# A change to a kernel

A Trainium2 kernel in raw Bass. Each change is traced through the code before it is run; then its result is given, and at the end why.

## The inputs

The reference program's inputs, by name, type and shape:

~~~text
x: float32 [16, 256, 256]
ctx_1024: float32 [16, 120, 256]
L0_attn_norm1_w: float32 [256]
L0_attn_norm2_w: float32 [256]
L0_attn_conv_w: float32 [256, 4]
L0_attn_conv_b: float32 [256]
L0_attn_wq: float32 [256, 256]
L0_attn_wk: float32 [256, 256]
L0_attn_wv: float32 [256, 256]
L0_attn_wb: float32 [256, 16]
L0_attn_wa: float32 [256, 16]
L0_attn_wo: float32 [256, 256]
L0_attn_wg: float32 [256, 691]
L0_attn_wu: float32 [256, 691]
L0_attn_wd: float32 [691, 256]
L0_xattn_Wq: float32 [256, 256]
L0_xattn_bq: float32 [256]
L0_xattn_Wk: float32 [256, 256]
L0_xattn_bk: float32 [256]
L0_xattn_Wv: float32 [256, 256]
L0_xattn_bv: float32 [256]
L0_xattn_Wo: float32 [256, 256]
L0_xattn_bo: float32 [256]
L0_ffn_Wr: float32 [256, 8]
L0_ffn_br: float32 [8]
L0_ffn_W1: float32 [8, 256, 1024]
L0_ffn_b1: float32 [8, 1024]
L0_ffn_W2: float32 [8, 1024, 512]
L0_ffn_b2: float32 [8, 512]
L0_ffn_W3: float32 [8, 512, 256]
L0_ffn_b3: float32 [8, 256]
~~~

## The kernel

This version passes the check below. Parts that the changes do not touch are left out, as marked.

~~~python
import math
from contextlib import ExitStack
from functools import partial
import concourse.bass as bass
from concourse import mybir
F32 = mybir.dt.float32
I32 = mybir.dt.int32
U32 = mybir.dt.uint32
ALU = mybir.AluOpType
ACT = mybir.ActivationFunctionType
AX = mybir.AxisListType.X
P = 128
NB, T, D = 16, 256, 256
G = D // P
J = T // P
JB, TB = J, P
R, Q, V = 8, 4, 4
CHUNKS = TB // R
H, HD = 16, 16
KC = 4
INNER = int(D * 2.7)
IC = -(-INNER // P)
# ... lines 23 to 28 left out
REGION = NTOK + P
# ... lines 30 to 36 left out
def pipeline(eng, count, depth, body, base=0, after=0, between={}):
    first = depth - 1 + (0 if base >= 2 else 2)
    def at(step):
        items = [base + step - d if 0 <= step - d < count else None for d in range(depth)]
        body(*(None if n is None else (n, n % 2, n // 2) for n in items))
    def looped(i, c):
        c += base
        return i * 2 + c, c % 2, i + c // 2
    loops = (count - first - after) // 2
    for step in range(first):
        at(step)
    with eng.Fori(0, loops) as i:
        for u in range(2):
            body(*(looped(i, first + u - d) for d in range(depth)))
    for step in range(first + 2 * loops, count + depth - 1):
        at(step)
        between.get(step, lambda: None)()
# ... lines 54 to 62 left out
def scan_state(arena, sem):
    s = {n: shaped(arena(math.prod(dims)), dims) for n, dims in (
        ("q", (2, TB, HD)), ("k", (2, TB, HD)),
        ("vo", (2, HD, TB)),
        ("gate", (JB, 2, 2, TB)),
        ("nab", (JB, 2, TB)),
        ("S", (2, R, HD, HD)),
        ("kn", (2, R, HD)),
        ("sk", (2, V, HD, HD + 1)),
        ("w", (2, HD)), ("outer", (2, HD, HD)), ("so", (2, Q, HD, HD)))}
# ... lines 73 to 77 left out
def next_keys(nc, s, jb, t, u, n):
    nc.vector.tensor_tensor(s["kn"][:, :, u:u + n], s["k"][:, :, bass.ds(t, n)],
                            s["nab"][:, jb, :, bass.ds(t, n)].rearrange("p h (t o) -> p h t o", o=1).to_broadcast([P, 2, n, HD]),
                            ALU.mult).then_inc(s["kn_done"], 1)
def next_values(nc, s, jb, vo, t, u, n):
    nc.vector.tensor_tensor(s["sk"][:, :, u:u + n, :, HD], vo[:, :, :, bass.ds(t, n)].rearrange("p h d t -> p h t d"),
                            s["gate"][:, jb, :, 0, bass.ds(t, n)].rearrange("p h (t o) -> p h t o", o=1).to_broadcast([P, 2, n, HD]),
# ... lines 85 to 88 left out
def scan_step(nc, dve, s, jb, vo, c, u, last=False):
# ... lines 90 to 93 left out
    keys = jb * (2 * CHUNKS - 1) + c * 2
    values = jb * (4 * CHUNKS - 1) + c * 4
    before, now = s["S"][:, :, (u - 1) % R], s["S"][:, :, u]
    for h in range(2):
        dve.wait_ge(s["S_done"], n(h))
        if h == 0 and u % 4 == 0:
            dve.wait_ge(s["kn_done"], keys + (1 if u or first else 0))
        nc.vector.tensor_tensor(s["sk"][:, h, u % V, :, 0:HD], before[:, h], s["kn"][:, h, u:u + 1].to_broadcast([P, HD, HD]),
                                ALU.mult).then_inc(s["sk_done"], 1)
    for h in range(2):
        dve.wait_ge(s["sk_done"], n(h))
        if h == 0 and u % 2 == 0:
            dve.wait_ge(s["v_done"], values + (max(u // 2, 1) if first else u // 2))
        nc.vector.tensor_reduce(s["w"][:, h], s["sk"][:, h, u % V], AX, ALU.add).then_inc(s["w_done"], 1)
    for h in range(2):
        dve.wait_ge(s["w_done"], n(h))
        nc.vector.tensor_tensor(s["outer"][:, h], s["w"][:, h].rearrange("p (v o) -> p v o", o=1).to_broadcast([P, HD, HD]),
                                s["k"][:, h, bass.ds(t, 1)].to_broadcast([P, HD, HD]), ALU.mult).then_inc(s["outer_done"], 1)
# ... lines 112 to 115 left out
    for h in range(2):
# ... lines 117 to 119 left out
        nc.vector.scalar_tensor_tensor(now[:, h], before[:, h], s["gate"][:, jb, h, 1, bass.ds(t, 1)], s["outer"][:, h],
                                       ALU.mult, ALU.add).then_inc(s["S_done"], 1)
def scan_chunk(nc, dve, s, jb, vo, c, last=False):
    for u in range(R):
        scan_step(nc, dve, s, jb, vo, c, u, last)
def read_out(nc, pool, s, jb, vo, c, z, h):
# ... lines 126 to 131 left out
    nc.gpsimd.tensor_tensor(x, s["S"][:, h, z * Q:(z + 1) * Q],
                            s["q"][:, h, now].rearrange("p t (o d) -> p t o d", o=1).to_broadcast([P, Q, HD, HD]),
                            ALU.mult).then_inc(s["S_read"][h], 1)
    pool.wait_ge(s["S_read"][h], done + 3)
    for f, half in enumerate((8, 4, 2)):
        nc.gpsimd.tensor_tensor(x[:, :, :, 0:half], x[:, :, :, 0:half], x[:, :, :, half:2 * half], ALU.add).then_inc(s["o_fold"][h], 1)
# ... lines 138 to 140 left out
def store_o(sp, s, k, jb, vo):
    for h in range(2):
        sp.wait_ge(s["o_done"][h], 1 + (jb + 1) * (TB // Q))
        sp.dma_start(k["o"][jb, h * (NB // 4):(h + 1) * (NB // 4)].rearrange("m g q (h d) t -> (m g q h) d t", d=HD), vo[:, h]).then_inc(s["o_out"], 16)
def front_and_scan(nc, sem, w, k, s, arena):
    ident = k["ident"]
    with ExitStack() as ctx:
# ... lines 148 to 160 left out
        taps = wkv[:].rearrange("p (c g f) -> p c g f", c=KC, g=G)
        xc = sb("xc", [P, 2, G, 2, TB])
        st = sb("st", [P, 3, G, 2 * TB])
        bst = sb("bst", [48, 2, TB])
        raw_q, raw_k, vo = (sb(n, [P, 2, HD, TB]) for n in ("raw_q", "raw_k", "vo"))
        values = [vo, s["vo"]]
        squares = shaped(arena(HD * TB), (HD, TB))
        lens, roots, rn = shaped(arena(4 * TB), (2, 2, TB)), sb("roots", [P, 2, 2, TB]), sb("rn", [P, 2, 2, TB])
        alpha_bias, len_eps = sb("alpha_bias", [P, 1]), sb("len_eps", [P, 1])
        wk, wv = (wkv[:, i * G * D:(i + 1) * G * D].rearrange("p (g n) -> p g n", g=G) for i in range(2))
        bk, bkp = sb("bk", [P, G]), sb("bkp", [P, G, 2])
        bv, ones = sb("bv", [1, D]), sb("ones", [1, CTX])
        number, bit, parity = sb("number", [P, 1], I32), sb("bit", [P, 1], I32), sb("parity", [P, 2])
        ct, cT = sb("ct", [CTX, 2, D]), sb("cT", [P, 2, G, CTX])
        kE = shaped(arena(2 * G * 2 * CTX), (2, G, 2, CTX))
        vP = sb("vP", [CTX, 2, H // 2, 2, 2 * HD])
        pT = ps("pT", [P, G, 2, TB])
        pp = ps("pp", [P, 4, G, 2 * TB])
        pa = ps("pa", [P, G, 2 * TB])
        pc = ps("pc", [P, G, CTX])
        pk = pa[:, :, 0:CTX]
        pv = ps("pv", [P, D])
        small_in, w_in, zeroed, set_up, n1_scaled, kv_in, taps_done, parity_done, bkp_done, halo_done = (
            sem("f_" + n) for n in ("small_in", "w_in", "zeroed", "set_up", "n1_scaled", "kv_in", "taps_done", "parity_done", "bkp_done", "halo_done"))
        x_in, ct_in, kv_out = ([sem(f"f_{n}{i}") for i in range(2)] for n in ("x_in", "ct_in", "kv_out"))
        out = [sem(f"f_out_{n}") for n in "qkvg"]
        (ss_done, ms_done, rstd_done, xn_done, T_done, tail_done, xT_done, conv_done, xc_done, proj_done, evac_done) = (
            sem("f_" + n) for n in ("ss_done", "ms_done", "rstd_done", "xn_done", "T_done", "tail_done", "xT_done", "conv_done",
                                    "xc_done", "proj_done", "evac_done"))
        raw_in = {n: [sem(f"f_raw_in_{n}{h}") for h in range(2)] for n in "kqv"}
        gate_in = [sem(f"f_gate_in{h}") for h in range(2)]
        gate_done, nab_done, sq_done, fold_done, root_done, rn_done, norm_done = (
            sem("f_" + n) for n in ("gate_done", "nab_done", "sq_done", "fold_done", "root_done", "rn_done",
                                    "norm_done"))
        cT_done, cT_out, k_done, v_done, kE_done, vP_done = (
            sem("f_" + n) for n in ("cT_done", "cT_out", "k_done", "v_done", "kE_done", "vP_done"))
        M = NB // 2
        NSMALL, NW = 4, 5
        SETUPS = 12
        TAPS = KC * G
        block = ctx.enter_context(nc.Block())
        @block.sync
        def _(sp):
            def load_rows(jb):
                def load(a):
                    n, s, m = a
                    if since(n, 2):
                        sp.wait_ge(xn_done, (n - 1) * 2)
                    sp.dma_start(xt[:, s], w["x"].rearrange("(m q) (j p) f -> j m p q f", q=2, p=P)[jb, bass.ds(n - jb * M, 1)]
                                 .rearrange("m p q f -> p (m q) f")).then_inc(x_in[s], 16)
                pipeline(sp, M, 1, load, base=jb * M)
# ... lines 212 to 225 stand in the diff
            load_rows(1)
            sp.wait_ge(conv_done, 2 * M * TAPS)
            for t, name in ((wk, "Wk"), (wv, "Wv")):
                sp.dma_start(t, w["L0_xattn_" + name].rearrange("(g p) n -> p g n", p=P)).then_inc(kv_in, 16)
            def contexts(a, b, c):
                if a:
                    n, slot, m = a
                    if since(n, 2):
                        sp.wait_ge(cT_done, n - 1)
                    sp.dma_start(ct[:, slot], w["ctx_1024"][bass.ds(n, 1)].rearrange("o c f -> c (o f)")).then_inc(ct_in[slot], 16)
                if c:
                    n, slot, m = c
                    sp.wait_ge(kE_done, (n + 1) * 2 * G)
                    sp.dma_start(k["kE"][bass.ds(n, 1)].rearrange("o p x -> p (o x)"), kE[:, slot].rearrange("p g a c -> p (g a c)")).then_inc(kv_out[slot], 16)
                    sp.wait_ge(vP_done, (n + 1) * 2)
                    sp.dma_start(k["vP"][bass.ds(n, 1)].rearrange("o p x -> p (o x)"), vP[:, slot].rearrange("c h a d -> c (h a d)")).then_inc(kv_out[slot], 16)
            pipeline(sp, NB, 3, contexts)
            for h in range(2):
                load_raw(1, h)
            for i in range(2):
                sp.wait_ge(kv_out[i], 32 * (NB // 2))
            store_o(sp, s, k, 0, values[0])
            sp.wait_ge(s["o_out"], 32)
        @block.gpsimd
        def _(pool):
            nc.gpsimd.memset(wba[:], 0.0).then_inc(set_up, 1)
            nc.gpsimd.memset(ident[:], 0.0).then_inc(zeroed, 1)
            nc.gpsimd.memset(k["exponent"][:], -0.5).then_inc(set_up, 1)
            nc.gpsimd.memset(k["eps"][:, 0], D * RMS_EPS).then_inc(set_up, 1)
            nc.gpsimd.memset(k["eps"][:, 1], LN_EPS).then_inc(set_up, 1)
            nc.gpsimd.memset(xT[:], 0.0).then_inc(set_up, 1)
            nc.gpsimd.memset(alpha_bias[:], GATE_BIAS).then_inc(set_up, 1)
            nc.gpsimd.memset(len_eps[:], RMS_EPS).then_inc(set_up, 1)
            nc.gpsimd.memset(ones[:], 1.0).then_inc(set_up, 1)
            nc.gpsimd.memset(vP[:], 0.0).then_inc(set_up, 1)
            nc.gpsimd.iota(number[:], [[0, 1]], base=0, channel_multiplier=1).then_inc(set_up, 1)
            nc.gpsimd.memset(s["S"][:, :, R - 1], 0.0).then_inc(set_up, 1)
            pool.wait_ge(zeroed, 1)
            nc.gpsimd.affine_select(out=ident[:], in_=ident[:], compare_op=ALU.not_equal, fill=1.0, base=0,
                                    pattern=[[-1, P]], channel_multiplier=1).then_inc(set_up, 1)
            pool.wait_ge(set_up, SETUPS)
            def inverse_rms(a):
                if a:
                    n, slot, m = a
                    pool.wait_ge(ss_done, (n + 1) * 2)
                    nc.gpsimd.tensor_tensor(ms[:, slot], ss[:, slot], k["eps"][:, 0], ALU.add).then_inc(ms_done, 1)
                    pool.wait_ge(ms_done, n + 1)
                    nc.gpsimd.tensor_tensor(rstd[:, slot], ms[:, slot], k["exponent"][:], ALU.pow).then_inc(rstd_done, 1)
            pipeline(pool, M, 1, inverse_rms)
            for h in range(2):
                pool.sem_inc(s["S_read"][h], 2)
                pool.sem_inc(s["o_done"][h], 1)
            pool.wait_ge(norm_done, 4)
            def outputs(c):
                for z in range(R // Q):
                    for h in range(2):
                        read_out(nc, pool, s, 0, values[0], c, z, h)
            for a in range(2):
                inverse_rms((M + a, a, M // 2))
                outputs(a)
            with pool.Fori(0, M // 2 - 1) as i:
                for u in range(2):
                    inverse_rms((i * 2 + (M + 2 + u), u, i + (M // 2 + 1)))
                    outputs(i * 2 + (2 + u))
            with pool.Fori(M, CHUNKS) as c:
                outputs(c)
        @block.vector
        def _(dve):
            dve.wait_ge(set_up, SETUPS)
            nc.vector.tensor_scalar(bit[:], number[:], HD.bit_length() - 1, 1, ALU.logical_shift_right, ALU.bitwise_and).then_inc(parity_done, 1)
            dve.wait_ge(parity_done, 1)
            nc.vector.tensor_copy(parity[:, 1:2], bit[:]).then_inc(parity_done, 1)
            dve.wait_ge(parity_done, 2)
            nc.vector.tensor_scalar(parity[:, 0:1], parity[:, 1:2], -1.0, 1.0, ALU.mult, ALU.add).then_inc(parity_done, 1)
            dve.wait_ge(small_in, 16 * NSMALL)
            nc.vector.tensor_scalar(n1[:], n1[:], float(D) ** 0.5, None, ALU.mult).then_inc(n1_scaled, 1)
            def step(a, b):
                if a:
                    n, slot, m = a
                    dve.wait_ge(rstd_done, n + 1)
                    if since(n, 2):
                        dve.wait_ge(T_done, n - 1)
                    for q in range(2):
                        nc.vector.tensor_scalar(xn[:, slot, q], xt[:, slot, q], rstd[:, slot, q:q + 1], None, ALU.mult).then_inc(xn_done, 1)
                if b:
                    n, slot, m = b
                    dve.wait_ge(xT_done, (n + 1) * G)
                    if since(n, 1):
                        dve.wait_ge(xc_done, n)
                    for c in range(KC):
                        for g in range(G):
                            src = xT[:, slot, g, :, c:c + TB]
                            if c == 0:
                                ins = nc.vector.tensor_scalar(acc[:, g], src, cw[:, g, 0:1], cb[:, g:g + 1], ALU.mult, ALU.add)
                            else:
                                dve.wait_ge(conv_done, n * TAPS + ((c - 1) * G + g + 1))
                                ins = nc.vector.scalar_tensor_tensor(acc[:, g], src, cw[:, g, c:c + 1], acc[:, g], ALU.mult, ALU.add)
                            ins.then_inc(conv_done, 1)
            def lengths(jb, h):
                p = jb * 2 + h
                def gates():
# ... lines 327 to 334 stand in the diff
                    for half in (8, 4, 2, 1):
                        if half < 8:
                            dve.wait_ge(fold_done, folds)
                        dst = squares[:, 0:half] if half > 1 else lens[:, h, i:i + 1]
                        nc.vector.tensor_tensor(dst, squares[:, 0:half], squares[:, half:2 * half], ALU.add).then_inc(fold_done, 1)
# ... lines 340 to 358 stand in the diff
                nc.vector.tensor_scalar(bkp[:, g], parity[:], bk[:, g:g + 1], None, ALU.mult).then_inc(bkp_done, 1)
# ... lines 360 to 369 stand in the diff
            dve.wait_ge(nab_done, 2)
            dve.wait_ge(norm_done, 4)
            scan_start(nc, s, 0, values[0])
            scan_chunk(nc, dve, s, 0, values[0], 0)
            with dve.Fori(1, CHUNKS - 2) as c:
                scan_chunk(nc, dve, s, 0, values[0], c)
            for h in range(2):
                parts = list(lengths(1, h))
                for u in range(R):
                    scan_step(nc, dve, s, 0, values[0], CHUNKS - 2 + h, u, last=h == 1)
                    if u % 2:
                        parts.pop(0)()
            dve.wait_ge(s["S_done"], 2 + 2 * TB)
            for h in range(2):
                normalise(1, h, 0)
            for h in range(2):
                dve.wait_ge(s["S_read"][h], 2 + TB // Q)
                normalise(1, h, 1)
            for h in range(2):
                dve.wait_ge(raw_in["v"][h], 32)
            dve.wait_ge(nab_done, 4)
            dve.wait_ge(norm_done, 8)
            scan_start(nc, s, 1, values[1])
        @block.scalar
        def _(act):
            with nc.allow_non_contiguous_dma(reason="small vectors"):
                act.dma_start(n1[:], column(w["L0_attn_norm1_w"])).then_inc(small_in, 16)
                act.dma_start(cb[:], column(w["L0_attn_conv_b"])).then_inc(small_in, 16)
                for g in range(G):
                    act.dma_start(cw[:, g], w["L0_attn_conv_w"][g * P:(g + 1) * P, :]).then_inc(small_in, 16)
                act.wait_ge(small_in, 16 * NSMALL)
                for i, name in enumerate(("L0_attn_wq", "L0_attn_wk", "L0_attn_wv")):
                    act.dma_start(wqkv[:, i], w[name].rearrange("(g p) n -> p g n", p=P)).then_inc(w_in, 16)
                act.wait_ge(set_up, 1)
                act.dma_start(wba[:, :, 0:H], w["L0_attn_wb"].rearrange("(g p) n -> p g n", p=P)).then_inc(w_in, 16)
                act.dma_start(wba[:, :, 32:32 + H], w["L0_attn_wa"].rearrange("(g p) n -> p g n", p=P)).then_inc(w_in, 16)
                act.dma_start(bk[:], column(w["L0_xattn_bk"])).then_inc(small_in, 16)
                act.dma_start(bv[:], row(w["L0_xattn_bv"], 1)).then_inc(small_in, 16)
            act.wait_ge(n1_scaled, 1)
            act.wait_ge(set_up, SETUPS)
            for c in range(KC):
                for g in range(G):
                    nc.scalar.activation(taps[:, c, g], ident[:], ACT.Copy, scale=cw[:, g, c:c + 1]).then_inc(taps_done, 1)
            def step(jb, a, b, c):
                if a:
                    n, slot, m = a
                    act.wait_ge(x_in[slot], m * 16 + 16)
                    if since(n, 2):
                        act.wait_ge(T_done, n - 1)
                    for q in range(2):
                        nc.scalar.activation(xn[:, slot, q], xt[:, slot, q], ACT.Square, accum_out=ss[:, slot, q:q + 1]).then_inc(ss_done, 1)
                if c:
# ... lines 422 to 437 left out
                if c:
                    projected(jb, c, 1)
                if a:
                    n, slot, m = a
                    act.wait_ge(T_done, n + 1)
                    if since(n, 2):
                        act.wait_ge(conv_done, (n - 1) * TAPS)
                    pair = bass.ds(n - jb * M, 1)
                    if jb:
                        nc.scalar.activation(xT[:, slot, :, :, 0:KC - 1], tail[:, pair].rearrange("p m g q t -> p (m g) q t"), ACT.Copy).then_inc(halo_done, 1)
                    for g in range(G):
                        nc.scalar.activation(xT[:, slot, g, :, KC - 1:], pT[:, g], ACT.Copy, scale=n1[:, g:g + 1]).then_inc(xT_done, 1)
                        if not jb:
                            nc.scalar.activation(tail[:, pair, g].rearrange("p m q t -> p (m q) t"), pT[:, g, :, TB - KC + 1:], ACT.Copy,
                                                 scale=n1[:, g:g + 1]).then_inc(tail_done, 1)
                if c:
                    projected(jb, c, 2)
                    gates(jb, c)
            def projected(jb, c, i):
                n, slot, m = c
                act.wait_ge(proj_done, n * 4 + (i + 1))
                if since(n, 1):
                    act.wait_ge(out[i], n * 16)
                nc.scalar.activation(st[:, i], pp[:, i], ACT.Copy).then_inc(evac_done, 1)
                act.wait_ge(evac_done, n * 4 + (i + 1))
                act.dma_start(k["qkv"][jb, i, bass.ds(n - jb * M, 1)].rearrange("m g q p t -> p (m g q) t"),
                              st[:, i].rearrange("p g (q t) -> p (g q) t", q=2)).then_inc(out[i], 16)
            def gates(jb, c):
                n, slot, m = c
                act.wait_ge(proj_done, n * 4 + 4)
                if since(n, 1):
                    act.wait_ge(out[3], n * 64)
                nc.scalar.activation(bst[:].rearrange("p q t -> p (q t)"), pp[0:48, 3, 0], ACT.Copy).then_inc(evac_done, 1)
                act.wait_ge(evac_done, n * 4 + 4)
                for i in range(2):
                    for g in range(G):
                        act.dma_start(k["gates"][jb, i, bass.ds(n - jb * M, 1), g].rearrange("m q h t -> h (m q) t"),
                                      bst[32 * i + g * H // G:32 * i + (g + 1) * H // G]).then_inc(out[3], 16)
            def lengths(jb, h):
                p = jb * 2 + h
                def gates():
                    act.wait_ge(gate_in[h], 32 * (jb + 1))
                    beta, alpha = (s["gate"][:, jb, h, i] for i in range(2))
                    nc.scalar.activation(beta, beta, ACT.Sigmoid).then_inc(gate_done, 1)
                    nc.scalar.activation(alpha, alpha, ACT.Sigmoid, bias=alpha_bias[:, 0:1]).then_inc(gate_done, 1)
                def square(i):
                    name, src = (("k", raw_k), ("q", raw_q))[i]
                    act.wait_ge(raw_in[name][h], 16 * (jb + 1))
                    if p or i:
                        act.wait_ge(fold_done, (p * 2 + i) * 4)
                    nc.scalar.activation(squares[:], src[:, h], ACT.Square).then_inc(sq_done, 1)
# ... lines 489 to 501 stand in the diff
            def keys_values(a, b):
                if a:
                    n, slot, m = a
                    act.wait_ge(cT_done, n + 1)
                    if since(n, 2):
                        act.wait_ge(v_done, n - 1)
                    nc.scalar.activation(cT[:, slot], pc[:], ACT.Copy).then_inc(cT_out, 1)
                if b:
                    n, slot, m = b
                    act.wait_ge(k_done, n + 1)
                    if since(n, 2):
                        act.wait_ge(kv_out[slot], m * 32)
                    for g in range(G):
                        for p in range(2):
                            nc.scalar.activation(kE[:, slot, g, p], pk[:, g], ACT.Identity, bias=bkp[:, g, p:p + 1],
                                                 scale=parity[:, p:p + 1]).then_inc(kE_done, 1)
                    act.wait_ge(v_done, n + 1)
                    for p in range(2):
                        nc.scalar.activation(vP[:, slot, :, p, p * HD:(p + 1) * HD],
                                             pv[0:CTX].rearrange("c (h p d) -> c h p d", p=2, d=HD)[:, :, p], ACT.Copy).then_inc(vP_done, 1)
            pipeline(act, NB, 2, keys_values)
            for h in range(2):
                for part in lengths(1, h):
                    part()
        @block.tensor
        def _(pe):
            pe.wait_ge(set_up, SETUPS)
            def step(jb, a, b, c_):
                if c_:
                    projections(c_, (0, 1), jb)
                if a:
                    n, slot, m = a
                    pe.wait_ge(xn_done, (n + 1) * 2)
                    if since(n, 1):
                        pe.wait_ge(xT_done, n * G)
                        if not jb:
                            pe.wait_ge(tail_done, n * G)
                    for q in range(2):
                        for g in range(G):
                            ins = nc.tensor.transpose(pT[:, g, q], xn[:, slot, q, g * P:(g + 1) * P], ident[:])
                    ins.then_inc(T_done, 1)
                if b and jb:
                    n, slot, m = b
                    pe.wait_ge(xT_done, (n + 1) * G)
                    if isinstance(n, int) and n == M:
                        pe.wait_ge(taps_done, TAPS)
                    if isinstance(n, int) and n == M:
                        pe.wait_ge(conv_done, M * TAPS)
                    else:
                        pe.wait_ge(xc_done, M + (n - M) * G)
                    for g in range(G):
# ... lines 553 to 575 left out
            pipeline(pe, M, 3, partial(step, 0))
            pe.wait_ge(tail_done, M * G)
            pipeline(pe, M, 3, partial(step, 1), base=M)
# ... lines 579 to 604 left out
            pipeline(pe, NB, 2, keys_values)
def scan_and_post(nc, sem, w, k, s, arena):
    ident, before, ones, total = k["ident"], k["before"], k["ones"], k["total"]
    SCALE = HD ** -0.5
    M, STAGES = NB // 2, "abfcde"
# ... lines 610 to 613 left out
    with ExitStack() as ctx:
# ... lines 615 to 625 left out
        gate, prod = sb("gate", [P, 2, 2 * P]), sb("prod", [P, IC, 2 * P])
        st6, mv, ve, rs = sb("st6", [P, 2, 6]), sb("mv", [P, 2, 2]), sb("ve", [P, 2]), sb("rs", [P, 2])
        kE, vP = sb("kE", [P, 2, G, 2, CTX]), sb("vP", [CTX, 2, H // 2, 2, 2 * HD])
# ... lines 629 to 638 left out
        py = ps("py", [P, 2, D])
# ... lines 640 to 653 left out
        (x1T_done, x1T_out, xb_done, q_done, q_out, score_done, max_done, exp_done, rec_done, norm_done) = (
            sem("p_" + n) for n in ("x1T_done", "x1T_out", "xb_done", "q_done", "q_out", "score_done", "max_done", "exp_done",
                                    "rec_done", "norm_done"))
# ... lines 657 to 675 left out
        def late(jb, n):
            return n >= M if isinstance(n, int) else jb
# ... lines 678 to 693 left out
        def _(sp):
# ... lines 695 to 709 left out
            def load(jb, step):
                on, a, b, f, c, d, e = at(jb, step)
                if "d" in on:
                    if since(d, 1):
                        sp.wait_ge(pv_done, d)
                    sp.dma_start(vP[:].rearrange("c q h a d -> c q (h a d)"),
                                 k["vP"].rearrange("(m q) c x -> m c q x", q=2)[bass.ds(d - M * late(jb, d), 1)].rearrange("m c q x -> c (m q) x")).then_inc(v_in, 16)
                if "a" in on:
# ... lines 718 to 722 left out
                    sp.dma_start(oT[:].rearrange("p g (q t) -> p (g q) t", q=2),
                                 k["o"][late(jb, a), bass.ds(a - M * late(jb, a), 1)].rearrange("m g q p t -> p (m g q) t")).then_inc(o_in, 16)
                if "c" in on:
                    if since(c, 1):
                        sp.wait_ge(score_done, c * HALVES)
                    sp.dma_start(kE[:].rearrange("p q g a c -> p q (g a c)"),
                                 k["kE"].rearrange("(m q) p x -> m p q x", q=2)[bass.ds(c - M * late(jb, c), 1)].rearrange("m p q x -> p (m q) x")).then_inc(k_in, 16)
                if "a" in on:
                    if since(a, 1):
                        sp.wait_ge(xh_done, a)
                    sp.dma_start(xt[:], w["x"].rearrange("(m q) (j p) f -> j m p q f", q=2, p=P)[late(jb, a), bass.ds(a - M * late(jb, a), 1)]
# ... lines 734 to 817 left out
        def _(dve):
# ... lines 819 to 827 left out
            def gated(b, i):
# ... lines 829 to 832 left out
                nc.vector.tensor_tensor(prod[0:c, i], gu(i)[0:c, 1], gate[0:c, i % 2], ALU.mult).then_inc(prod_done, 1)
# ... lines 834 to 858 left out
            def inverse_sums(n, q):
                dve.wait_ge(exp_done, n * HALVES + 2 * (q + 1))
                if since(n, 1):
                    dve.wait_ge(norm_done, n * 2 + q - 1)
                nc.vector.reciprocal(rc[:, q], sm[:, q]).then_inc(rec_done, 1)
            def normalise(n, q):
                dve.wait_ge(rec_done, n * 2 + (q + 1))
                nc.vector.tensor_tensor(pr[:, q], pr[:, q], rc[:, q].rearrange("p (h o) -> p h o", o=1).to_broadcast([P, H, CTX]),
                                        ALU.mult).then_inc(norm_done, 1)
# ... lines 868 to 911 left out
            def step(jb, step):
# ... lines 913 to 921 left out
                if "d" in on and late(jb, d):
                    normalise(d, 1)
# ... lines 924 to 943 left out
                if "c" in on:
                    inverse_sums(c, 0)
                    if late(jb, c):
                        normalise(c, 0)
# ... lines 948 to 984 left out
        def _(act):
# ... lines 986 to 1003 left out
                                               accum_out=sm[:, x // 2, head:head + 1])
                ins.then_inc(exp_done, 1)
            def normalise(n, q):
                act.wait_ge(rec_done, n * 2 + (q + 1))
                for head in range(H):
                    ins = nc.scalar.activation(pr[:, q, head], pr[:, q, head], ACT.Copy, scale=rc[:, q, head:head + 1])
                ins.then_inc(norm_done, 1)
            def silu(b, i):
                c = width(i)
                act.wait_ge(gu_done, b * IC + (i + 1))
                if since(b, 1) or i >= 2:
                    act.wait_ge(prod_done, b * IC + (i - 1))
                nc.scalar.activation(gate[0:c, i % 2], gu(i)[0:c, 0], ACT.Silu).then_inc(gate_done, 1)
            def copied(n, done, out, used, dst, src):
                act.wait_ge(done, n + 1)
                if since(n, 1):
                    act.wait_ge(used[0], n * used[1])
                nc.scalar.activation(dst, src, ACT.Copy).then_inc(out, 1)
            def squares(a):
                act.wait_ge(h_done, a + 1)
                if since(a, 1):
                    act.wait_ge(T_done, a)
                for q in range(2):
                    nc.scalar.activation(hn[:, q], h[:, q], ACT.Square, accum_out=ss[:, q:q + 1]).then_inc(ss_done, 1)
            def normed(a):
                act.wait_ge(rstd_done, a + 1)
                for q in range(2):
                    nc.scalar.activation(hn[:, q], h[:, q], ACT.Copy, scale=rstd[:, q:q + 1]).then_inc(hn_done, 1)
            def step(jb, step):
                on, a, b, f, c, d, e = at(jb, step)
                if "c" in on:
                    copied(c, x1T_done, x1T_out, (q_done, 1), x1T[:], pT[:])
                if "d" in on:
                    probabilities(d, (0, 1))
                if "c" in on:
                    act.wait_ge(q_done, c + 1)
                    if since(c, 1):
                        act.wait_ge(score_done, c * HALVES)
                    for g in range(G):
                        nc.scalar.activation(qT[:, g], pq[:, g], ACT.Identity, bias=bq[:, g:g + 1], scale=SCALE).then_inc(q_out, 1)
                if "d" in on:
                    probabilities(d, range(2, 8))
                if "c" in on:
                    exponential(c, 0)
                    exponential(c, 1)
                if "d" in on:
                    copied(d, pv_done, pv_out, (att_done, 1), aT[:], pq[:])
                if "c" in on:
                    exponential(c, 2)
                if "b" in on:
                    act.wait_ge(xh_done, b + 1)
                    if "f" in on or since(f, 1):
# ... lines 1056 to 1061 stand in the diff
                if "b" in on:
                    silu(b, 0)
                    silu(b, 1)
                if "a" in on:
                    normed(a)
                if "b" in on:
                    silu(b, 2)
                    silu(b, 3)
                if "d" in on:
                    copied(d, x2T_done, x2T_out, (logit_done, 1), x2T[:], pT[:])
                if "b" in on:
                    silu(b, 4)
                    silu(b, 5)
                if "a" in on:
                    act.wait_ge(T_done, a + 1)
                    if "b" in on or since(b, 1):
                        act.wait_ge(gu_done, (b + 1 if "b" in on else b) * IC)
# ... lines 1079 to 1086 stand in the diff
            pe.wait_ge(w_in, 16 * NW)
            pe.wait_ge(set_up, 9)
            def transposed(dst, src, done):
                for q in range(2):
                    for g in range(G):
                        ins = nc.tensor.transpose(dst[:, g, q * P:(q + 1) * P], src[:, q, g * P:(g + 1) * P], ident[:])
                ins.then_inc(done, 1)
            def by_rows(dst, rows, wt, done):
                for q in range(2):
                    for g in range(G):
                        ins = nc.tensor.matmul(dst[:, q], rows[:, g, q * P:(q + 1) * P], wt[:, g], start=(g == 0), stop=(g == G - 1))
                ins.then_inc(done, 1)
            def gate_up(b, i):
                c = width(i)
                if i == 0:
                    pe.wait_ge(hT_done, (b + 1) * G)
                if i == 4:
                    pe.wait_ge(prod_done, b * IC + 2)
                for which, wt in enumerate((wg, wu)):
                    for g in range(G):
                        ins = nc.tensor.matmul(gu(i)[0:c, which], wt[:, g, i * P:i * P + c], hT[:, g], start=(g == 0), stop=(g == G - 1))
                ins.then_inc(gu_done, 1)
            def down(f, q):
                if q == 0:
                    pe.wait_ge(prod_done, (f + 1) * IC)
                    if since(f, 1):
                        pe.wait_ge(r_done, f)
                for i in range(IC):
                    c = width(i)
                    ins = nc.tensor.matmul(py[:, q], prod[0:c, i, q * P:(q + 1) * P], wd[0:c, i], start=(i == 0), stop=(i == IC - 1))
                ins.then_inc(down_done, 1)
            def queries(c):
                pe.wait_ge(x1T_out, c + 1)
                for go in range(G):
                    for g in range(G):
                        ins = nc.tensor.matmul(pq[:, go], wq[:, g, go * P:(go + 1) * P], x1T[:, g], start=(g == 0), stop=(g == G - 1))
                ins.then_inc(q_done, 1)
            def score(c, x):
                q = x // 2
                if x == 0:
                    pe.wait_ge(q_out, (c + 1) * G)
                    pe.wait_ge(k_in, c * 16 + 16)
                if x >= 2:
                    pe.wait_ge(exp_done, c * HALVES + (x - 1))
                for g in range(G):
                    for i in range(2):
                        group = x % 2 * 2 + i
                        rows = slice(32 * group, 32 * group + 32)
                        ins = nc.tensor.matmul(pX[:, x % 2, i, g * 2 * CTX:(g + 1) * 2 * CTX], qT[rows, g, q * P:(q + 1) * P],
                                               kE[rows, q, g].rearrange("p a c -> p (a c)"), start=True, stop=True)
                ins.then_inc(score_done, 1)
            def probabilities(d, some):
                for j in some:
                    q, x = j // 4, j % 4
                    if x == 0:
                        pe.wait_ge(norm_done, d * 2 + (q + 1))
# ... lines 1143 to 1147 left out
            def values(d):
# ... lines 1149 to 1167 left out
            def step(jb, step):
# ... lines 1169 to 1188 left out
                if "c" in on:
                    queries(c)
# ... lines 1191 to 1208 left out
                if "d" in on:
                    values(d)
# ... lines 1211 to 1248 left out
def load_expert(sp, w, k, e):
    wt, w_in = k["wt"], k["w_in"]
    C1, C2 = F1 // P, F2 // P
    at = lambda part, first, n: wt[:, e % WBUFS * WROW + WPARTS[part] + first:e % WBUFS * WROW + WPARTS[part] + first + n]
# ... lines 1253 to 1258 left out
    for i, (dst, src, c) in enumerate(pieces):
        if e * WDMAS + i:
            sp.wait_ge(w_in, 16 * (e * WDMAS + i))
        sp.dma_start(dst if c is None else dst.rearrange("p (c n) -> p c n", c=c), src).then_inc(w_in, 16)
def dispatch(nc, sem, w, k):
# ... lines 1264 to 1266 left out
    with ExitStack() as ctx:
        sb = lambda n, s, d=F32: ctx.enter_context(nc.sbuf_tensor("d_" + n, s, d))
        sums = ctx.enter_context(nc.psum_tensor("d_sums", [P, NE], F32))
# ... lines 1270 to 1280 left out
        def close(eng, some):
            eng.wait_ge(ends, 2)
            for e in some:
                after = eng.value_load(row_end[0:1, e:e + 1], min_val=0, max_val=NE * REGION - P)
                eng.dma_start(k["routed"][bass.ds(after, P), :], k["empty"][:]).then_inc(k["empty_out"], 16)
# ... lines 1286 to 1293 left out
        def _(pe):
            nc.tensor.matmul(sums[:], ones[:], total[:, 0], start=True, stop=True).then_inc(counted, 1)
        @block.vector
        def _(dve):
            over = lambda x: x.rearrange("p (o e) -> p o e", o=1).to_broadcast([P, SLOTS, NE])
            dve.wait_ge(counted, 1)
            nc.vector.tensor_copy(row_end[:], sums[:]).then_inc(ends, 1)
            nc.vector.tensor_tensor(tokens[:], sums[:], row_start[:], ALU.subtract).then_inc(ends, 1)
# ... lines 1302 to 1309 left out
            while d < NE:
                dve.wait_ge(tables, m)
                src, dst = upto[(m - 3) % 2], upto[(m - 2) % 2]
                nc.vector.tensor_tensor(dst[:, NE:], src[:, NE:], src[:, NE - d:2 * NE - d], ALU.add).then_inc(tables, 1)
# ... lines 1314 to 1342 left out
def experts(nc, sem, w, k, out):
# ... lines 1344 to 1346 left out
    with ExitStack() as ctx:
# ... lines 1348 to 1367 left out
        py = ps("py", [P, D])
# ... lines 1369 to 1388 left out
        def _(pool):
# ... lines 1390 to 1409 left out
            pipeline(pool, SLOTS, 2, step)
# ... lines 1411 to 1413 left out
        def _(dve):
# ... lines 1415 to 1453 left out
            pipeline(dve, SLOTS, 2, step)
        @block.scalar
        def _(act):
# ... lines 1457 to 1480 left out
            pipeline(act, SLOTS, 2, step, after=2)
        @block.tensor
        def _(pe):
# ... lines 1484 to 1542 left out
            pipeline(pe, SLOTS, 2, step)
# ... lines 1544 to 1548 left out
def build(nc, w, out):
    k = {
        "qkv": nc.dram_tensor("qkv", (JB, 3, NB // 2, G, 2, P, TB), F32, kind="Internal").ap(),
        "gates": nc.dram_tensor("gates", (JB, 2, NB // 2, G, 2, H // G, TB), F32, kind="Internal").ap(),
        "o": nc.dram_tensor("o", (JB, NB // 2, G, 2, P, TB), F32, kind="Internal").ap(),
        "kE": nc.dram_tensor("kE", (NB, P, G * 2 * CTX), F32, kind="Internal").ap(),
        "vP": nc.dram_tensor("vP", (NB, CTX, H * 2 * HD), F32, kind="Internal").ap(),
        "routed": nc.dram_tensor("routed", (NE * REGION + P, XROW), F32, kind="Internal").ap(),
    }
    with ExitStack() as ctx:
        sb = lambda n, s, d=F32: ctx.enter_context(nc.sbuf_tensor(n, s, d))
        sem = lambda n: ctx.enter_context(nc.semaphore(n))
# ... lines 1561 to 1564 left out
        k["before"] = sb("before", [P, P])
# ... lines 1566 to 1600 left out
~~~

## The check

Each version is built for the chip and then run in the instruction-level simulator with its race detector on. The run must end, and the outputs must be finite and agree with the reference within bounds. A version can fail by a data race, a semaphore race, a deadlock, NaN or inf, wrong values, a read of memory that it has not written, or a refusal by the build. The simulator fills memory that was never written with NaN and refuses most reads of bytes that still belong to an earlier tile. The race detector takes semaphore waits and drains, with what follows from them, as order. Queue order serves between TensorE's matmuls and transposes, except in the row-tile case below; on another engine it does not order a compute instruction's write after an earlier compute instruction's read, whatever the distance. It also counts as data races, when nothing orders them, two engines on one PSUM bank and 32-partition quadrant, reads included; two matmuls from different row tiles of one tiling mode into one bank and quadrant; and two Pool instructions in which different Q7 cores both read or both write the same 16 partitions, the cores being counted from each operand's start partition. A wait on an engine's compute instruction covers its earlier compute instructions. Most reads of SBUF or PSUM bytes last written under another tensor's name are refused, padding included.

## Change 1, to the kernel above

~~~diff
--- before.py
+++ after.py
@@ -212,14 +212,16 @@
             def load_raw(jb, h):
                 pairs = M * jb + M // 2 * (h + 1)
                 half = lambda x: x[h * (M // 2):(h + 1) * (M // 2)]
-                sp.wait_ge(out[3], 64 * pairs)
-                for i in range(2):
-                    sp.dma_start(s["gate"][:, jb, h, i], half(k["gates"][jb, i]).rearrange("m g q h t -> (m g q h) t")).then_inc(gate_in[h], 16)
                 if jb:
                     sp.wait_ge(norm_done, 4 * jb)
-                for i, name, dst in ((1, "k", raw_k), (0, "q", raw_q), (2, "v", values[jb])):
-                    sp.wait_ge(out[i], 16 * pairs)
-                    sp.dma_start(dst[:, h], half(k["qkv"][jb, i]).rearrange("m g q (h d) t -> (m g q h) d t", d=HD)).then_inc(raw_in[name][h], 16)
+                for i, name, dst in ((1, "k", raw_k), (0, "q", raw_q), (3, None, None), (2, "v", values[jb])):
+                    if i == 3:
+                        sp.wait_ge(out[i], 64 * pairs)
+                        for x in range(2):
+                            sp.dma_start(s["gate"][:, jb, h, x], half(k["gates"][jb, x]).rearrange("m g q h t -> (m g q h) t")).then_inc(gate_in[h], 16)
+                    else:
+                        sp.wait_ge(out[i], 16 * pairs)
+                        sp.dma_start(dst[:, h], half(k["qkv"][jb, i]).rearrange("m g q (h d) t -> (m g q h) d t", d=HD)).then_inc(raw_in[name][h], 16)
             load_rows(0)
             for h in range(2):
                 load_raw(0, h)
@@ -327,8 +329,6 @@
                     dve.wait_ge(gate_done, 2 * (p + 1))
                     beta, alpha = (s["gate"][:, jb, h, i] for i in range(2))
                     nc.vector.scalar_tensor_tensor(s["nab"][:, jb, h], beta, -1.0, alpha, ALU.mult, ALU.mult).then_inc(nab_done, 1)
-                    if jb:
-                        dve.wait_ge(norm_done, 4)
                 def sums(i):
                     folds = (p * 2 + i) * 4
                     dve.wait_ge(sq_done, p * 2 + i + 1)
@@ -340,19 +340,18 @@
                         folds += 1
                 def inverse():
                     dve.wait_ge(root_done, p + 1)
+                    if jb:
+                        dve.wait_ge(norm_done, 4)
                     nc.vector.reciprocal(rn[:, h], roots[:, h]).then_inc(rn_done, 1)
-                return gates, partial(sums, 0), partial(sums, 1), inverse
+                return partial(sums, 0), partial(sums, 1), inverse, gates
             def normalise(jb, h, i):
                 dst, src, name = ((s["k"], raw_k, "k"), (s["q"], raw_q, "q"))[i]
                 dve.wait_ge(raw_in[name][h], 16 * (jb + 1))
                 dve.wait_ge(rn_done, jb * 2 + h + 1)
                 nc.vector.tensor_tensor(dst[:, h], src[:, h].rearrange("p d t -> p t d"),
                                         rn[:, h, i].rearrange("p (t o) -> p t o", o=1).to_broadcast([P, TB, HD]), ALU.mult).then_inc(norm_done, 1)
-            gates, keys, queries, inverse = lengths(0, 0)
-            def first_set():
-                gates()
-                keys()
-            pipeline(dve, M, 2, step, between={M - 1: first_set, M: queries})
+            keys, queries, inverse, gates = lengths(0, 0)
+            pipeline(dve, M, 2, step, between={M - 1: keys, M: queries})
             dve.wait_ge(small_in, 16 * (NSMALL + 2))
             dve.wait_ge(parity_done, 3)
             for g in range(G):
@@ -360,10 +359,14 @@
             inverse()
             for i in range(2):
                 normalise(0, 0, i)
-            for part in lengths(0, 1):
-                part()
+            gates()
+            keys, queries, inverse, gates = lengths(0, 1)
+            keys()
+            queries()
+            inverse()
             for i in range(2):
                 normalise(0, 1, i)
+            gates()
             dve.sem_inc(s["S_done"], 2)
             for h in range(2):
                 dve.wait_ge(raw_in["v"][h], 16)
@@ -489,13 +492,10 @@
                 def root():
                     act.wait_ge(fold_done, (p + 1) * 8)
                     nc.scalar.activation(roots[:, h], lens[:, h], ACT.Sqrt, bias=len_eps[:, 0:1]).then_inc(root_done, 1)
-                return gates, partial(square, 0), partial(square, 1), root
-            gate_0, keys, queries, root = lengths(0, 0)
-            def first_set():
-                gate_0()
-                keys()
-            pipeline(act, M, 3, partial(step, 0), after=2, between={M - 2: first_set, M - 1: queries, M: root})
-            for part in lengths(0, 1):
+                return partial(square, 0), partial(square, 1), root, gates
+            keys, queries, root, set_gates = lengths(0, 0)
+            pipeline(act, M, 3, partial(step, 0), after=2, between={M - 2: keys, M - 1: queries, M: root})
+            for part in (set_gates, *lengths(0, 1)):
                 part()
             pipeline(act, M, 3, partial(step, 1), base=M)
             act.wait_ge(bkp_done, G)
@@ -1056,6 +1056,8 @@
                         act.wait_ge(r_done, f + 1 if "f" in on else f)
                     nc.scalar.activation(kept[:], xh[:], ACT.Copy).then_inc(kept_done, 1)
                 if "c" in on:
+                    if not late(jb, c):
+                        normalise(c, 0)
                     exponential(c, 3)
                 if "a" in on:
                     squares(a)
@@ -1079,8 +1081,7 @@
                     for g in range(G):
                         nc.scalar.activation(hT[:, g], pm[:, g], ACT.Copy, scale=n2[:, g:g + 1]).then_inc(hT_done, 1)
                 if "c" in on and not late(jb, c):
-                    for q in range(2):
-                        normalise(c, q)
+                    normalise(c, 1)
             steps(act, step)
         @block.tensor
         def _(pe):
~~~

### Trace

**Step 1. Hunks in order.**
- SP `load_raw`: DMA order per (jb, h) becomes k, q, gates, v. The `out[3]` wait moves in front of the gate loads, and `norm_done` for jb=1 comes first. Touches `raw_k`, `raw_q`, `s["gate"]`, `values[jb]`, `gate_in`, `raw_in`.
- DVE `lengths`: the `norm_done >= 4` wait moves from `gates` to `inverse`; the returned order is sums 0, sums 1, inverse, gates.
- DVE jb=0: `between` holds only keys and queries; `gates()` runs after both `normalise(0, h, i)`.
- ACT `lengths`: order is square 0, square 1, root, gates. `set_gates` for (0,0) runs after the pipeline.
- ACT post phase: for a non-late c, `normalise(c, 0)` goes before `exponential(c, 3)`, and `normalise(c, 1)` stays at the step's end.

**Step 2. Are the SP loads still behind their DRAM writers?**
M = 8, so pairs = 4, 8, 12, 16. k waits `out[1] >= 64` for (0,0), q `out[0] >= 64`, gates `out[3] >= 256`, v `out[2] >= 64`. `projected` waits `out[i] >= n*16` before evacuating pair n, so only one store per semaphore is in flight, and a full multiple means that every earlier pair has landed. The gates use `out[3] >= n*64` likewise. Each read keeps its own wait.

**Step 3. jb=1 overwrites.**
`raw_k` and `raw_q` are overwritten behind `norm_done >= 4`, which all four `normalise(0,h,i)` raise. `s["gate"][:, 1]` is a different slice from jb=0. `values[1]` is `s["vo"]`, not the `vo` being scanned. No byte loses its guard.

**Step 4. Can jb=1 increments meet a jb=0 wait?**
ACT waits `gate_in[h] >= 32` for jb=0 before it enters its jb=1 pipeline, and SP's second gate load needs `out[3] >= 64*12` from that pipeline: ordered. For `raw_in["v"][h] >= 16`, DVE now waits shortly after the moved (0,1) `gates()`. The second v load needs jb=1 projections. Those need the jb=1 pairs' rstd from Pool, and Pool runs `outputs(0)` before `inverse_rms` of M+1. That read-out consumes chunk 0's states, issued after DVE's v wait. The chain remains.

**Step 5. ACT/DVE trips at jb=0, run for deadlock.**
ACT pipeline: first = 4, loops = (8-4-2)//2 = 1, tail steps 6, 7, 8, 9; `between` fires at 6 (keys), 7 (queries), 8 (root). DVE: first = 3, loops = 2, tail steps 7 and 8, keys at 7, queries at 8.
- ACT after step 6 waits `raw_in["k"][0] >= 16`. SP needs `out[1] >= 64`; pair 4 is already projected at step 6. SP's last row load waits `xn_done >= 12`, which DVE reaches at pair 5.
- ACT after step 7 waits `fold_done >= 4`. DVE folds keys after its step 7, needing pair 7's statistics, which ACT issued in step 7, and `xT_done >= 14` from ACT step 6.
- ACT after step 8 waits `fold_done >= 8`. DVE's queries follow its step 8 and `sq_done >= 2`. Met.
- After the pipeline: ACT `set_gates` waits `gate_in[0] >= 32`, whose loads need only `out[3] >= 256`. DVE runs `inverse` (`root_done >= 1`), normalises, then waits `gate_done >= 2`. ACT's next square waits `fold_done >= 8`, already reached.
- (0,1): square 1 waits `fold_done >= 12`, root 16, then gates; DVE takes sums, `root_done >= 2`, normalises, then `gate_done >= 4`. The orders match, so no cycle.

**Step 6. Does the moved `norm_done` wait expose a buffer?**
It guards `rn`: the jb=0 `normalise` reads it, and the jb=1 `reciprocal` overwrites it. It now stands directly before that reciprocal. The folds now stand ahead of it. `lens[:, h]` was last read by roots 0 and 1, and DVE waited `root_done >= 2` in `inverse` of (0,1). `squares` is handed over by `sq_done` and `fold_done`. ACT's jb=1 write of `roots[:, h]` follows `fold_done >= (p+1)*8`; those folds are later DVE instructions than the jb=0 reciprocal, so a wait on them covers it.

**Step 7. jb=1 parts inside the scan.**
R = 8, so u = 1, 3, 5, 7 pops four parts; all of sums 0, sums 1, inverse, gates run for each h. ACT plays the same order: p=2 needs `fold_done` 16, 20, 24; p=3 needs 24, 28, 32. DVE's gates wait `gate_done >= 6` and `>= 8`. Before the second scan DVE waits `nab_done >= 4` and `norm_done >= 8`. Alpha is covered by `gate_done >= 8`.

**Step 8. jb=0 scan start.**
`gates()` of h=1 is followed by `dve.wait_ge(nab_done, 2)` and `norm_done >= 4`, before `scan_start`. Both nab slices are therefore complete.

**Step 9. Post phase: is `pr[:, 0]` ready?**
`normalise(c, 0)` waits `rec_done >= 2c+1`. DVE's reciprocal waited `exp_done >= 4c+2`, thus exponentials 0 and 1, which write q = 0. That transitively orders ACT's own in-place read and write. `exponential(c, 3)` touches q = 1 (`x // 2`), so it is disjoint from `pr[:, 0]` and `sm[:, 0]`. The operands are SBUF with a [P,1] scale, the same form as before; no PSUM bank is added.

**Step 10. `norm_done` counts.**
Order on ACT stays q=0 then q=1. DVE's next `inverse_sums(n, 0)` waits 2n-1, the old reader of `rc[:, 0]`; q=1 waits 2n. PE waits `2d+1` and `2d+2`. At n = 8 DVE takes over the increments: its `normalise(8,0)` follows `exp_done >= 34`, raised by ACT after its final `normalise(7,1)`. The two engines' increments stay ordered.

**Step 11. Can ACT now block DVE before `inverse_sums(c, 0)`?**
ACT stops after exponentials 0 to 2 and `kept`, while exponential 3, `squares(a)` and every `silu` are still behind. A cycle would need DVE to wait, directly or through another engine, for one of those or for other later ACT work before its reciprocal. The printed DVE order has `normalise(d,1)` at the front for late d, then unseen lines 924-943, then `inverse_sums(c, 0)`, which needs exponentials 0 and 1 and, from c = 1 on, `norm_done >= 2c-1`. PE's score 3 needs `exp_done >= 4c+2`, already raised. The `kept` waits (`xh_done`, `r_done`) were in front of exponential 3 before. The printed lines show no cycle; the unseen lines cannot be decided.

**Step 12. Weighing.**
The riskiest new access is the early in-place `normalise(c, 0)`; `act.wait_ge(rec_done, n * 2 + (q + 1))`, through DVE's `exp_done` wait, closes its data order. The remaining risk is a hang if unseen DVE work before the reciprocal depends on later ACT work. The front-phase reordering matches across SP, ACT and DVE. The forecast is that the version passes.

Verdict before the run: it passes the check (chance of passing: 84 in 100).

### Result

The version passed the check.

## Why change 1 passed

A near version deadlocked:

~~~text
DeadlockException: Deadlock detected!
simulate(): machine quiescent with 22 timeline(s) still parked — deadlock:
  core 0 I-1021: parked on SemWait { wait: SyncWait { sync_type: semaphore, id: 155, ant_name: Some("f_gate_done"), wait_mode: sem_ge_imm, wait_value: Some(2), wait_reg: None }, receive_overhead_ns: 7 }
  core 0 I-14615: parked on SemWait { wait: SyncWait { sync_type: semaphore, id: 139, ant_name: Some("f_xn_done"), wait_mode: sem_ge_reg, wait_value: None, wait_reg: Some("SP_tmp_112") }, receive_overhead_ns: 0 }
[cut]
~~~

From that version to this one:

~~~diff
--- before.py
+++ after.py
@@ -496,5 +496,5 @@
             keys, queries, root, set_gates = lengths(0, 0)
             pipeline(act, M, 3, partial(step, 0), after=2, between={M - 2: keys, M - 1: queries, M: root})
-            for part in (*lengths(0, 1), set_gates):
+            for part in (set_gates, *lengths(0, 1)):
                 part()
             pipeline(act, M, 3, partial(step, 1), base=M)
~~~

The place that could most easily have broken is where the (0, 0) gates were moved on both engines. DVE now runs `inverse()`, both `normalise(0, 0, i)`, then `gates()`, which waits `gate_done` for 2. Only then does it fold the (0, 1) keys. ACT must therefore apply both (0, 0) sigmoids before anything that needs those folds.

`for part in (set_gates, *lengths(0, 1))` does this. `set_gates` needs only `gate_in[0]` at 32. The next square waits `fold_done` for 8, already reached; the one after waits for 12, which DVE can now supply.

The near version put `set_gates` last. There ACT's second (0, 1) square waits `fold_done` for 12, but DVE folds those keys only after `gate_done` reaches 2. The sigmoids that raise it stand behind that square. The message shows I-1021 parked on `f_gate_done` with value 2, which fits DVE's wait. The ACT partner is likely, since the printed part of the message does not name it. The `f_xn_done` wait with a register value is likely SP in `load_rows(1)`, a consequence.

The deciding rule comes from the code's in-order waits: no engine may wait for an increment that stands behind a wait on its own later work.

The trace in hindsight. The forecast was right. Step 5 decided it: it places `set_gates` before the (0, 1) squares and finds `fold_done` 8 already reached, then 12 and 16 in matching order. It did not spell out the opposite ACT order, which the near version ran into. Recounted: the ACT tail steps 6 to 9, the DVE tail steps 7 and 8, and the waits 4, 8, 12 and 16 hold, as do 16 to 32 in step 7. Step 11 rested partly on left-out DVE lines; the pass settles its doubt about a hang in the simulator, and no chip run is shown.

To carry over. When a stage is moved within the instruction order of two engines that hand work back and forth, write both orders side by side and check that each awaited increment stands ahead of any wait that needs the waiter's later work.
